# A change to a kernel

A Trainium2 kernel in raw Bass. Each change is traced through the code before it is run; then its result is given, and at the end why.

## The inputs

From the reference program:

~~~python
kernel_name = 'mk_flamingo_gated_d1_seqx_r2_5f55a1'
~~~

The reference program's inputs, by name, type and shape:

~~~text
x: float32 [8, 512, 512]
ctx_1024: float32 [8, 512, 512]
g_xattn: float32 [1]
g_ffn: float32 [1]
L0_xattn_wqg: float32 [512]
L0_xattn_bqg: float32 [512]
L0_xattn_wkg: float32 [512]
L0_xattn_bkg: float32 [512]
L0_xattn_wvg: float32 [512]
L0_xattn_bvg: float32 [512]
L0_xattn_wql: float32 [512]
L0_xattn_bql: float32 [512]
L0_xattn_wkl: float32 [512]
L0_xattn_bkl: float32 [512]
L0_xattn_wvl: float32 [512]
L0_xattn_bvl: float32 [512]
L0_xattn_wp: float32 [512]
L0_xattn_bp: float32 [512]
L0_ffn_w1: float32 [2048, 512]
L0_ffn_b1: float32 [2048]
L0_ffn_w2: float32 [512, 2048]
L0_ffn_b2: float32 [512]
~~~

## The kernel

This version passes the check below. Parts that the changes do not touch are left out, as marked.

~~~python
from contextlib import ExitStack
import concourse.bass as bass
from concourse import mybir
P = 128
F32 = mybir.dt.float32
BF16 = mybir.dt.bfloat16
ALU = mybir.AluOpType
ACT = mybir.ActivationFunctionType
AX = mybir.AxisListType
RMAX = bass.bass_isa.ReduceOp.max
EPS = 1e-5
QP = 127.0
MIN_RANGE = 1e-6
MAGIC = 12582912.0
def gated_xattn_ffn(nc, x, ctx, ctxT, gates, cols, bp, b2, wk, bk_blocks, wk_blocks, bq_rows, w1T, w2T, out):
    B, N, D = x.shape
    HID = w1T.shape[1]
    NH = D // P
    NT = N // P
    KH = HID // P
    T = B * NT
    SCALE = float(D) ** -0.5
    PIECES = 8
    PW = NH * HID // PIECES
    SLOTS = 3
    CH = 4
    CW = KH // CH * N
# ... lines 28 to 34 left out
    w2_v = w2T.rearrange("(q k p) n -> q p k n", p=P, q=PIECES)
    spill = nc.dram_tensor("spilled_hidden", (SPILLED * CH, P, CW), F32, kind="Internal").ap()
    with ExitStack() as es:
        def sb(name, shape, dt):
            return es.enter_context(nc.sbuf_tensor(name, shape, dt))
        def sem(name):
            return es.enter_context(nc.semaphore(name))
        X = sb("X", [P, B, NT, D], F32)
        w1q = sb("w1q", [P, NH * HID], BF16)
        w2q = sb("w2q", [P, KH * D], BF16)
        ring = sb("ring", [P, SLOTS * CH, CW], F32)
        mid = sb("mid", [P, 3072], F32)
        ident = sb("ident", [P, P], F32)
        identb = sb("identb", [P, P], BF16)
        colv = sb("colv", [P, 9 * NH + KH], F32)
        tg = sb("tg", [P, 2], F32)
        st = sb("st", [P, NT, 6], F32)
        ln = sb("ln", [P, 5, NT], F32)
        ve1 = sb("ve1", [P, NT], F32)
        nmean1 = sb("nmean1", [P, NT], F32)
        rstd1 = sb("rstd1", [P, NT], F32)
        nmr1 = sb("nmr1", [P, NT], F32)
        half = sb("half", [P, T], F32)
# ... lines 58 to 63 stand in the diff
        Z = sb("Z", [P, 2 * NH], F32)
        rZ = sb("rZ", [P, 2 * NH], F32)
        rw = sb("rw", [P, 2 * NH], F32)
        sums = sb("sums", [P, T], F32)
        nmean = sb("nmean", [P, T], F32)
        ssq = sb("ssq", [P, T], F32)
        mxd = sb("mxd", [P, T], F32)
        rstd = sb("rstd", [P, T], F32)
        hmax = sb("hmax", [P, B * CH], F32)
        bias1 = sb("bias1", [P, KH], F32)
        sc = sb("sc", [P, 24], F32)
        (W1MAX, W1ALL, SW1, ISW1, W2MAX, W2ALL, SW2, ISW2, XMAX, XALL, XROOT, SX, ISX, S1,
         HMAX, HALL, SH, ISH, S2, PHALF) = (sc[:, i:i + 1] for i in range(20))
        w1max4, w2max4 = hmax[:, 0:4], hmax[:, 4:8]
# ... lines 78 to 85 left out
        q_sb = cut(NT * D).rearrange("p (i h d) -> p i h d", i=NT, h=NH)
        sq_sb = cut(NT * D).rearrange("p (i d) -> p i d", i=NT)
        S_sb = cut(2 * D).rearrange("p (j e) -> p j e", e=P)
        E_sb = cut(2 * D).rearrange("p (j e) -> p j e", e=P)
        dg_sb = cut(2 * D).rearrange("p (j e) -> p j e", e=P)
        M_sb = cut(D).rearrange("p (h e) -> p h e", h=NH)
        L_sb = cut(P)
        ones = cut(P)
        sel = cut(40)
        w_stage = flat[:, 2 * CH * CW:]
        w2f = w2q[:, :].bitcast(F32)
        Tn_sb = w2f[:, 0:1024].rearrange("p (j e) -> p j e", e=P)
        W2o = w2f[:, 1024:2048].rearrange("p (j e) -> p j e", e=P)
        bvb = w2f[:, 2048:3072].rearrange("p (j e) -> p j e", e=P)
        c_sb = w2f[:, 3072:3584]
        Tl_sb = w2f[:, 3584:4096].rearrange("p (h e) -> p h e", h=NH)
        wk_rows = w2f[:, 0:1024].rearrange("p (j e) -> p j e", e=P)
        Rh = mid[:, 0:1024]
        wkm = mid[:, 1024:2048]
        ksum = mid[:, 2048:2560].rearrange("p (h e) -> p h e", h=NH)
        bpt = mid[:, 2560:3072]
        xqT = mid[:, :].bitcast(BF16).rearrange("p (s k n) -> p s k n", s=SLOTS, k=NH)
        b2t = mid[:, 0:512]
        hq = w1q[:, :].rearrange("p (c k n) -> p c k n", c=CH, n=N)
        WQ, BQ, WV, BV = \
            [[colv[:, (4 * g + c) * NH:(4 * g + c + 1) * NH] for g in range(2)] for c in range(4)]
        WP = colv[:, 8 * NH:9 * NH]
# ... lines 113 to 120 stand in the diff
        O_BANK = [5, 6, 7, 5]
        psX = PS[:, 4:6, :].bitcast(BF16).rearrange("p a (k n) -> p (a k) n", n=N)
        cols_in, gates_in, wk_in, bp_in, blocks_in, b2_in = (sem(n) for n in
            ("cols_in", "gates_in", "wk_in", "bp_in", "blocks_in", "b2_in"))
        x_in = [sem(f"x_in{s}") for s in range(2)]
        k_in = [sem(f"k_in{s}") for s in range(2)]
        cT_in = [sem(f"cT_in{s}") for s in range(2)]
        w1_in = sem("w1_in")
        w2_in = sem("w2_in")
        zeroed = sem("zeroed")
        ident_ready = sem("ident_ready")
        consts = sem("consts")
        tanh_ready = sem("tanh_ready")
        setup = sem("setup")
        bn_done, ln_step, ln1_done, pow_done, nmr_done = (sem(n) for n in
            ("bn_done", "ln_step", "ln1_done", "pow_done", "nmr_done"))
        q_done, ks_step, g_done, sk_done, rh_done = (sem(n) for n in
            ("q_done", "ks_step", "g_done", "sk_done", "rh_done"))
        a_step, aT_done, L_done, r_done = (sem(n) for n in ("a_step", "aT_done", "L_done", "r_done"))
        gw_done, s_done, nb_done, exp_done = (sem(n) for n in ("gw_done", "s_done", "nb_done", "exp_done"))
        rz_done, rw_done, dg_done, t_done, tn_done, tl_done = (sem(n) for n in
            ("rz_done", "rw_done", "dg_done", "t_done", "tn_done", "tl_done"))
# ... lines 143 to 148 stand in the diff
        xs_step, xs_pow, scales = (sem(n) for n in ("xs_step", "xs_pow", "scales"))
        y_done, xq_done, xT_done, xqT_done = (sem(n) for n in ("y_done", "xq_done", "xT_done", "xqT_done"))
        h_done, gelu_done, hm_done = (sem(n) for n in ("h_done", "gelu_done", "hm_done"))
        spilled = [sem(f"spilled{s}") for s in range(SLOTS)]
        back_in = [[sem(f"back_in{s}_{c}") for c in range(CH)] for s in range(SLOTS)]
        hs_step, hscale = sem("hs_step"), sem("hscale")
        b2_done, xb_done, hy_done, hq_done = (sem(n) for n in ("b2_done", "xb_done", "hy_done", "hq_done"))
        hq_used = [sem(f"hq_used{c}") for c in range(CH)]
# ... lines 157 to 168 stand in the diff
                    body(SLOTS * j + s, s, j, False)
            for g in range(B // SLOTS * SLOTS, B):
                body(g, g % SLOTS, g // SLOTS, g == B - 1)
        def positions(eng, body):
            with eng.Fori(0, 2) as j:
                for k in range(SLOTS):
                    body(SLOTS * j + k, j * -SPILLED + (SPILLED + k), (SPILLED + k) % SLOTS, j,
                         j if k % 2 == 0 else j * -1 + 1)
            for p in range(2 * SLOTS, B):
                body(p, (p + SPILLED) % B, (p + SPILLED) % SLOTS, p // SLOTS, p % 2)
# ... lines 179 to 208 stand in the diff
                    sp.dma_start(spill[g * CH + c], ring[:, (g % SLOTS) * CH + c, :]).then_inc(spilled[g % SLOTS], 16)
            for p in range(B):
                if p + SLOTS < B:
                    g, s = (p + SLOTS + SPILLED) % B, (p + SPILLED) % SLOTS
                    for c in range(CH):
                        sp.wait_ge(hq_done, CH * p + c + 1)
                        if p == 0 and c == 0:
                            for n in range(SLOTS):
                                sp.wait_ge(spilled[n], 16 * CH * len(range(n, SPILLED, SLOTS)))
                        sp.dma_start(ring[:, s * CH + c, :], spill[g * CH + c]).then_inc(back_in[s][c], 16)
                if p >= 1:
                    g = (p - 1 + SPILLED) % B
                    sp.wait_ge(out_done, NT * (p + 1))
                    sp.dma_start(out_v[g], X[:, g, :, :]).then_inc(stored, 16)
            g = (B - 1 + SPILLED) % B
            for i in range(NT):
                sp.wait_ge(out_done, NT * B + i + 1)
                sp.dma_start(out_v[g, :, i, :], X[:, g, i, :]).then_inc(stored, 16)
            sp.wait_ge(stored, 16 * (B - 1 + NT))
        @block.gpsimd
        def _(pool):
            nc.gpsimd.memset(ident[:, :], 0.0).then_inc(zeroed, 1)
            nc.gpsimd.memset(L_sb[0:40, :], 0.0).then_inc(zeroed, 1)
            nc.gpsimd.memset(Rh[0:40, :], 0.0).then_inc(zeroed, 1)
            nc.gpsimd.memset(sel[:, 0:32], 0.0)
            nc.gpsimd.memset(sel[:, 32:40], 1.0)
            nc.gpsimd.memset(ones, 1.0)
            nc.gpsimd.memset(half[:, :], -0.5)
            nc.gpsimd.memset(PHALF, 0.5)
            for s in range(2):
                nc.gpsimd.memset(k_sb[s][:, :, :, P:HEAD], 1.0).then_inc(consts, 1)
# ... lines 240 to 290 stand in the diff
            pool.wait_ge(mxd_done, B)
            for n, q in enumerate((3, 2, 0, 1)):
                w = w_stage[:, q * CW:(q + 1) * CW]
                nc.gpsimd.tensor_scalar(w, w, ISW2, MAGIC, ALU.mult, ALU.add).then_inc(w2y_done, 1)
                pool.wait_ge(w2y_done, n + 1)
                nc.gpsimd.tensor_scalar(w2q[:, q * CW:(q + 1) * CW], w, -MAGIC, 1.0,
                                        ALU.add, ALU.mult).then_inc(w2q_done, 1)
            pool.wait_ge(hs_step, 1)
            nc.gpsimd.partition_all_reduce(HALL, HMAX, P, RMAX).then_inc(h_all, 1)
            pool.wait_ge(b2_done, 1)
            def position(p, g, s, turn, par):
                xg = X[:, g, :, :]
                nc.gpsimd.tensor_tensor(xg, xg, b2t.rearrange("p (i d) -> p i d", i=1).to_broadcast([P, NT, D]),
                                        ALU.add).then_inc(xb_done, 1)
            positions(pool, position)
        @block.scalar
        def _(act):
            act.dma_start(colv[:, :], cols).then_inc(cols_in, 16)
            act.dma_start(tg[:, :], gates.to_broadcast([P, 2])).then_inc(gates_in, 16)
            act.dma_start(wk_rows.rearrange("p j e -> p (j e)"), wk.to_broadcast([P, 2 * D])).then_inc(wk_in, 16)
            act.dma_start(bpt, bp.to_broadcast([P, D])).then_inc(bp_in, 16)
            act.wait_ge(zeroed, 3)
            act.dma_start(Rh[0:8, :], bk_blocks).then_inc(blocks_in, 16)
            act.dma_start(wkm[32:40, :], wk_blocks).then_inc(blocks_in, 16)
# ... lines 315 to 364 stand in the diff
                act.wait_ge(spilled[s], 16 * CH * turn)
                for h in range(KH):
                    c = h // (KH // CH)
                    if h == 0 and s == 0:
                        act.wait_ge(hm_done, CH * SLOTS * turn)
                    if h == 0 and s > 0:
                        act.wait_ge(hm_done, (turn * SLOTS) * CH)
# ... lines 372 to 374 left out
                    nc.scalar.activation(ring[:, s * CH + c, (h % CH) * N:(h % CH + 1) * N], PS[:, h % 4, :], ACT.Gelu,
                                         scale=S1, bias=bias1[:, h:h + 1]).then_inc(gelu_done, 1)
            groups(act, group)
            act.wait_ge(h_done, KH * B)
            act.dma_start(b2t, b2.to_broadcast([P, D])).then_inc(b2_in, 16)
            act.wait_ge(hscale, 1)
            def position(p, g, s, turn, par):
                for c in range(CH):
                    act.wait_ge(back_in[s][c], 16 * turn)
                    r = ring[:, s * CH + c, :]
                    nc.scalar.activation(r, r, ACT.Copy, scale=ISH, bias=MAGIC).then_inc(hy_done, 1)
            positions(act, position)
        @block.vector
        def _(dve):
# ... lines 389 to 393 left out
            for g in range(2):
                for h in range(NH):
                    j = NH * g + h
                    V.tensor_scalar(W2o[:, j, :], wk_rows[:, j, :], WQ[g][:, h:h + 1], None, ALU.mult)
                    V.tensor_scalar(bvb[:, j, :], ones, BV[g][:, h:h + 1], None, ALU.mult)
                V.tensor_scalar(nbq[:, NH * g:NH * g + NH], BQ[g], float(N), None, ALU.mult)
            dve.wait_ge(tanh_ready, 1)
            for g in range(2):
                V.tensor_scalar(wp2[:, NH * g:NH * g + NH], WP, 2.0, tg[:, 0:1], ALU.mult, ALU.mult)
            dve.wait_ge(bp_in, 16)
            V.tensor_scalar(bpt, bpt, tg[:, 0:1], None, ALU.mult)
            dve.wait_ge(ident_ready, 1)
            V.tensor_copy(identb[:, :], ident[:, :]).then_inc(setup, 1)
            def statistics(b, s):
# ... lines 408 to 414 stand in the diff
                V.tensor_tensor(ln[:, 2], st[:, :, 2], st[:, :, 5], ALU.add).then_inc(ln_step, 1)
                dve.wait_ge(ln_step, 5 * b + 3)
                V.tensor_tensor(ln[:, 3], ln[:, 1], ln[:, 1], ALU.mult).then_inc(ln_step, 1)
                V.tensor_scalar(ln[:, 4], ln[:, 2], 1.0 / D, EPS, ALU.mult, ALU.add).then_inc(ln_step, 1)
                V.tensor_scalar(nmean1[:, :], ln[:, 0], -0.5, None, ALU.mult).then_inc(ln1_done, 1)
                dve.wait_ge(ln_step, 5 * b + 5)
# ... lines 421 to 443 stand in the diff
                for j in range(2 * NH):
                    V.tensor_tensor_reduce(S_sb[:, j, :], S_sb[:, j, :], psR[:, j, :], 1.0, -3.0e38, ALU.add, ALU.max,
                                           mx[:, j:j + 1]).then_inc(s_done, 1)
                dve.wait_ge(s_done, 8 * b + 8)
                V.tensor_scalar(nb[:, :], mx[:, :], -SCALE, None, ALU.mult).then_inc(nb_done, 1)
# ... lines 449 to 502 stand in the diff
            dve.wait_ge(mxd_done, B)
            dve.wait_ge(xs_step, 2)
            V.tensor_tensor(mxd[:, :], mxd[:, :], sums[:, :], ALU.mult).then_inc(xs_step, 1)
            dve.wait_ge(xs_step, 3)
            V.tensor_reduce(XMAX, mxd[:, :], AX.X, ALU.max).then_inc(xs_step, 1)
            def w2_max(k):
                dve.wait_ge(w2_in, 16 * PIECES)
                V.tensor_reduce(w2max4[:, k:k + 1], w_stage[:, k * CW:(k + 1) * CW], AX.X, ALU.max,
# ... lines 511 to 517 stand in the diff
            V.tensor_tensor(S1, SX, SW1, ALU.mult).then_inc(xs_step, 1)
            dve.wait_ge(xs_step, 7)
            V.tensor_scalar(rstd[:, :], rstd[:, :], ISX, None, ALU.mult).then_inc(xs_step, 1)
            V.tensor_scalar(bias1[:, :], B1, S1, None, ALU.mult).then_inc(scales, 1)
            def quantise_x(g, s, turn):
                if not (isinstance(g, int) and g == 0):
                    dve.wait_ge(spilled[s], 16 * CH * turn)
                if s == 2:
                    dve.wait_ge(w2q_done, 2)
                dve.wait_ge(xs_step, 8)
                yt = ring[:, s * CH + 3, :].rearrange("p (i d) -> p i d", i=NT)
                xq = ring[:, s * CH + 2, 0:CW // 2].bitcast(BF16)
                for i in range(NT):
                    V.tensor_scalar(yt[:, i, :], X[:, g, i, :],
                                    nmean[:, bass.ds(4 * g + i, 1)], rstd[:, bass.ds(4 * g + i, 1)],
                                    ALU.add, ALU.mult).then_inc(y_done, 1)
                dve.wait_ge(y_done, 4 * g + 4)
                V.tensor_scalar(xq, yt.rearrange("p i d -> p (i d)"), MAGIC, MAGIC, ALU.add,
                                ALU.subtract).then_inc(xq_done, 1)
# ... lines 537 to 539 left out
            def group_max(g, s, c):
                dve.wait_ge(gelu_done, KH * g + (c + 1) * KH // CH)
                V.tensor_reduce(hmax[:, bass.ds(CH * g + c, 1)], ring[:, s * CH + c, :], AX.X, ALU.max,
                                apply_absolute_value=True).then_inc(hm_done, 1)
# ... lines 544 to 548 left out
            V.tensor_reduce(W2MAX, w2max4, AX.X, ALU.max).then_inc(w2_step, 1)
            dve.wait_ge(w2_all, 1)
            V.tensor_scalar(SW2, W2ALL, MIN_RANGE, 1.0 / QP, ALU.max, ALU.mult).then_inc(w2_step, 1)
            dve.wait_ge(w2_step, 6)
            V.reciprocal(ISW2, SW2).then_inc(w2_step, 1)
# ... lines 554 to 563 left out
            dve.wait_ge(hm_done, B * CH)
            V.tensor_reduce(HMAX, hmax[:, :], AX.X, ALU.max).then_inc(hs_step, 1)
            dve.wait_ge(h_all, 1)
            V.tensor_scalar(SH, HALL, MIN_RANGE, 1.0 / QP, ALU.max, ALU.mult).then_inc(hs_step, 1)
            dve.wait_ge(hs_step, 2)
            V.reciprocal(ISH, SH).then_inc(hscale, 1)
            V.scalar_tensor_tensor(S2, SH, SW2, tg[:, 1:2], ALU.mult, ALU.mult).then_inc(hs_step, 1)
            dve.wait_ge(hs_step, 3)
            dve.wait_ge(b2_in, 16)
            V.tensor_scalar(b2t, b2t, S2, None, ALU.mult).then_inc(b2_done, 1)
            def finish(p, g, par):
                dve.wait_ge(xb_done, p + 1)
                dve.wait_ge(hq_used[CH - 1], p + 1)
                for i in range(NT):
                    xi = X[:, g, i, :]
                    V.scalar_tensor_tensor(xi, PS[:, par * NT + i, :], S2, xi,
                                           ALU.mult, ALU.add).then_inc(out_done, 1)
            def chunk(p, s, c):
                dve.wait_ge(hy_done, CH * p + c + 1)
                dve.wait_ge(hq_used[c], p)
                V.tensor_scalar(hq[:, c].rearrange("p k n -> p (k n)"), ring[:, s * CH + c, :], MAGIC, None,
# ... lines 585 to 587 left out
            def position(p, g, s, turn, par):
                chunk(p, s, CH - 1)
                if not (isinstance(p, int) and p == B - 1):
                    for c in range(CH - 1):
                        chunk(p + 1, (s + 1) % SLOTS, c)
                finish(p, g, par)
            positions(dve, position)
        @block.tensor
# ... lines 596 to 655 stand in the diff
                xq = ring[:, s * CH + 2, 0:CW // 2].bitcast(BF16).rearrange("p (i k d) -> p i k d", i=NT, k=NH)
                for k in range(NH):
                    for i in range(NT):
                        mm = nc.tensor.transpose(psX[:, k, i * P:(i + 1) * P], xq[:, i, k, :], identb[:, :])
                mm.then_inc(xT_done, 1)
            w1v = w1q[:, :].rearrange("p (k n) -> p k n", k=NH)
            pe.wait_ge(w1q_done, PIECES)
            transposes(0, 0)
            def group(g, s, turn, last):
                pe.wait_ge(xqT_done, g + 1)
                for h in range(KH):
                    if h == 3 * KH // 4 and not last:
# ... lines 668 to 672 left out
                    for k in range(NH):
                        mm = nc.tensor.matmul(PS[:, h % 4, :], w1v[:, k, h * P:(h + 1) * P], xqT[:, s, k, :],
                                              start=(k == 0), stop=(k == NH - 1))
                    mm.then_inc(h_done, 1)
# ... lines 677 to 679 left out
            pe.wait_ge(gelu_done, KH * B)
            def position(p, g, s, turn, par):
                pe.wait_ge(out_done, NT * p)
                for c in range(CH):
                    pe.wait_ge(hq_done, CH * p + c + 1)
                    for k in range(KH // CH):
                        kk = c * (KH // CH) + k
                        for i in range(NT):
                            mm = nc.tensor.matmul(PS[:, par * NT + i, :],
                                                  hq[:, c, k, i * P:(i + 1) * P], w2v[:, kk, :],
                                                  start=(kk == 0), stop=(kk == KH - 1))
                    mm.then_inc(hq_used[c], 1)
            positions(pe, position)
_OUT = ((8, 512, 512), "float32")
def kernel(**inputs):
# ... lines 695 to 699 left out
    B, N, D = v["x"].shape
    NH = D // P
# ... lines 702 to 734 left out
~~~

## The check

Each version is built for the chip and then run in the instruction-level simulator with its race detector on. The run must end, and the outputs must be finite and agree with the reference within bounds. A version can fail by a data race, a semaphore race, a deadlock, NaN or inf, wrong values, a read of memory that it has not written, or a refusal by the build. The simulator fills memory that was never written with NaN and refuses most reads of bytes that still belong to an earlier tile. The race detector takes semaphore waits and drains, with what follows from them, as order. Queue order serves between TensorE's matmuls and transposes, except in the row-tile case below; on another engine it does not order a compute instruction's write after an earlier compute instruction's read, whatever the distance. It also counts as data races, when nothing orders them, two engines on one PSUM bank and 32-partition quadrant, reads included; two matmuls from different row tiles of one tiling mode into one bank and quadrant; and two Pool instructions in which different Q7 cores both read or both write the same 16 partitions, the cores being counted from each operand's start partition. A wait on an engine's compute instruction covers its earlier compute instructions. Most reads of SBUF or PSUM bytes last written under another tensor's name are refused, padding included.

## Change 1, to the kernel above

~~~diff
--- before.py
+++ after.py
@@ -58,6 +58,7 @@
         acol = sb("acol", [P, 2 * NH], F32)
         nbq = sb("nbq", [P, 2 * NH], F32)
         wp2 = sb("wp2", [P, 2 * NH], F32)
+        pfence = sb("pfence", [P, 1], F32)
         fence = sb("fence", [P, 1], F32)
         mx = sb("mx", [P, 2 * NH], F32)
         nb = sb("nb", [P, 2 * NH], F32)
@@ -113,8 +114,8 @@
         B1 = colv[:, 9 * NH:9 * NH + KH]
         PS = es.enter_context(nc.psum_tensor("PS", [P, 8, 512], F32))
         psG = PS[:, 0:2, 0:2 * HEAD].rearrange("p a (h e) -> p a h e", h=2)
-        psR = PS[:, 2:4, :].rearrange("p a (h e) -> p (a h) e", e=P)
-        psT = psR
+        psR = PS[:, 0:2, :].rearrange("p a (h e) -> p (a h) e", e=P)
+        psT = PS[:, 2:4, :].rearrange("p a (h e) -> p (a h) e", e=P)
         psK = PS[0:40, 4, :]
         psA = PS[0:8, 4, 0:P]
         psC = PS[:, 4, :]
@@ -143,6 +144,7 @@
         m_done, c_done, csb_done, xc_done = (sem(n) for n in ("m_done", "c_done", "csb_done", "xc_done"))
         o_done, x2_done, nm_done, sq_done, mxd_done = (sem(n) for n in
             ("o_done", "x2_done", "nm_done", "sq_done", "mxd_done"))
+        fence_done, ve_done, rstd_done = (sem(n) for n in ("fence_done", "ve_done", "rstd_done"))
         w1_step, w1y_done, w1q_done = (sem(n) for n in ("w1_step", "w1y_done", "w1q_done"))
         w1_all, w2_all, x_all, h_all = (sem(n) for n in ("w1_all", "w2_all", "x_all", "h_all"))
         w2_step, w2y_done, w2q_done = (sem(n) for n in ("w2_step", "w2y_done", "w2q_done"))
@@ -157,12 +159,19 @@
         out_done, stored = sem("out_done"), sem("stored")
         def loads(b, s):
             return (b - s) * 8 + 16
-        def batches(eng, body):
-            body(0, 0, True, False)
-            with eng.Fori(0, (B - 2) // 2) as j:
-                body(2 * j + 1, 1, False, False)
-                body(2 * j + 2, 0, False, False)
-            body(B - 1, 1, False, True)
+        def on(b):
+            return not isinstance(b, int) or 0 <= b < B
+        def wait(eng, semaphore, n):
+            if not isinstance(n, int) or n > 0:
+                eng.wait_ge(semaphore, n)
+        def steps(eng, body):
+            for b in range(-2, 2):
+                body(b, b % 2)
+            with eng.Fori(0, (B - 4) // 2) as j:
+                for s in range(2):
+                    body(2 * j + 2 + s, s)
+            for b in range(B - 2, B + 2):
+                body(b, b % 2)
         def groups(eng, body):
             with eng.Fori(0, B // SLOTS) as j:
                 for s in range(SLOTS):
@@ -179,30 +188,45 @@
         block = es.enter_context(nc.Block())
         @block.sync
         def _(sp):
-            def load(b, s):
+            def load_x(b, s):
                 sp.dma_start(X[:, b, :, :], x_v[b]).then_inc(x_in[s], 16)
+            def load_k(b, s):
+                wait(sp, g_done, b - 1)
+                wait(sp, ks_step, 3 * (b - 1))
                 sp.dma_start(k_sb[s][:, :, :, 0:P],
                              ctx_v[b].rearrange("p i (h e) -> p i h e", h=NH)).then_inc(k_in[s], 16)
+            def load_cT(b, s):
+                wait(sp, o_done, 4 * (b - 1))
                 sp.dma_start(cT_sb[s], ctxT[b]).then_inc(cT_in[s], 16)
-            load(0, 0)
-            load(1, 1)
+            def load_w2(q):
+                sp.wait_ge(w1q_done, q + 1)
+                sp.dma_start(w_stage[:, bass.ds(q * PW, PW)].rearrange("p (k n) -> p k n", n=D),
+                             w2_v[q]).then_inc(w2_in, 16)
+            load_x(0, 0)
+            load_k(0, 0)
+            load_x(1, 1)
+            load_k(1, 1)
+            load_cT(0, 0)
             for k in range(NH):
                 sp.dma_start(w_stage.rearrange("p (k a n) -> p k a n", k=NH, n=PW)[:, k], w1_v[:, k]).then_inc(w1_in, 16)
-            def next_batch(b, s):
-                sp.wait_ge(g_done, b + 1)
-                sp.wait_ge(ks_step, 3 * b + 3)
-                sp.wait_ge(o_done, 4 * b + 4)
-                load(b + 2, s)
-                sp.wait_ge(w1q_done, b + 1)
-                sp.dma_start(w_stage[:, bass.ds(b * PW, PW)].rearrange("p (k n) -> p k n", n=D),
-                             w2_v[b]).then_inc(w2_in, 16)
-            with sp.Fori(0, (B - 2) // 2) as j:
-                next_batch(2 * j, 0)
-                next_batch(2 * j + 1, 1)
+            load_cT(1, 1)
+            load_x(2, 0)
+            load_k(2, 0)
+            load_x(3, 1)
+            def refill(b, s):
+                load_cT(b, s)
+                if on(b + 1):
+                    load_k(b + 1, 1 - s)
+                if on(b + 2):
+                    load_x(b + 2, s)
+                load_w2(b - 2)
+            with sp.Fori(0, (B - 4) // 2) as j:
+                for s in range(2):
+                    refill(2 * j + 2 + s, s)
             for b in range(B - 2, B):
-                sp.wait_ge(w1q_done, b + 1)
-                sp.dma_start(w_stage[:, b * PW:(b + 1) * PW].rearrange("p (k n) -> p k n", n=D),
-                             w2_v[b]).then_inc(w2_in, 16)
+                refill(b, b % 2)
+            for q in range(B - 2, B):
+                load_w2(q)
             for g in range(SPILLED):
                 for c in range(CH):
                     sp.wait_ge(gelu_done, KH * g + (c + 1) * KH // CH)
@@ -240,51 +264,56 @@
             pool.wait_ge(zeroed, 3)
             nc.gpsimd.affine_select(out=ident[:, :], in_=ident[:, :], compare_op=ALU.not_equal, fill=1.0, base=0,
                                     pattern=[[-1, P]], channel_multiplier=1).then_inc(ident_ready, 1)
-            def weights_free(b):
-                pool.wait_ge(t_done, b)
+            def diagonals(b):
+                wait(pool, t_done, b)
                 pool.wait_ge(rw_done, b + 1)
-            def stage1(b, s):
-                pool.wait_ge(ln1_done, b * 2 + 2)
-                pool.wait_ge(q_done, 4 * b)
+                nc.gpsimd.tensor_tensor(pfence[:, :], half[:, 0:1], half[:, 0:1], ALU.add).then_inc(fence_done, 1)
+                for j in range(2 * NH):
+                    nc.gpsimd.tensor_scalar(dg_sb[:, j, :], ident[:, :], rw[:, j:j + 1], 1.0,
+                                            ALU.mult, ALU.mult).then_inc(dg_done, 1)
+            def add_row(b):
+                pool.wait_ge(csb_done, b + 1)
+                nc.gpsimd.tensor_tensor(X[:, b, :, :], X[:, b, :, :],
+                                        c_sb.rearrange("p (i d) -> p i d", i=1).to_broadcast([P, NT, D]),
+                                        ALU.add).then_inc(xc_done, 1)
+            def rstd_x(b):
+                pool.wait_ge(ln1_done, 2 * b + 2)
+                wait(pool, q_done, 4 * b)
+                wait(pool, fence_done, b - 1)
                 nc.gpsimd.tensor_tensor(rstd1[:, :], ve1[:, :], half[:, 0:NT], ALU.pow).then_inc(pow_done, 1)
                 pool.wait_ge(pow_done, b + 1)
-                if not (isinstance(b, int) and b == 0):
-                    weights_free(b - 1)
                 nc.gpsimd.tensor_tensor(nmr1[:, :], nmean1[:, :], rstd1[:, :], ALU.mult).then_inc(nmr_done, 1)
             def key_sum(b, s):
                 pool.wait_ge(k_in[s], loads(b, s))
-                pool.wait_ge(sk_done, b)
+                wait(pool, sk_done, b)
                 k = k_sb[s]
                 nc.gpsimd.tensor_tensor(ksum, k[:, 0, :, 0:P], k[:, 1, :, 0:P], ALU.add).then_inc(ks_step, 1)
                 for i in range(2, NT):
                     pool.wait_ge(ks_step, 3 * b + i - 1)
                     nc.gpsimd.tensor_tensor(ksum, ksum, k[:, i, :, 0:P], ALU.add).then_inc(ks_step, 1)
-            stage1(0, 0)
-            key_sum(0, 0)
-            pool.wait_ge(ident_ready, 1)
-            pool.wait_ge(w1_step, 5)
-            nc.gpsimd.partition_all_reduce(W1ALL, W1MAX, P, RMAX).then_inc(w1_all, 1)
-            def batch(b, s, first, last):
-                if not last:
-                    stage1(b + 1, 1 - s)
-                if last:
-                    weights_free(b)
-                for j in range(2 * NH):
-                    nc.gpsimd.tensor_scalar(dg_sb[:, j, :], ident[:, :], rw[:, j:j + 1], 1.0,
-                                            ALU.mult, ALU.mult).then_inc(dg_done, 1)
-                if not last:
-                    key_sum(b + 1, 1 - s)
-                pool.wait_ge(csb_done, b + 1)
-                nc.gpsimd.tensor_tensor(X[:, b, :, :],
-                                        X[:, b, :, :],
-                                        c_sb.rearrange("p (i d) -> p i d", i=1).to_broadcast([P, NT, D]),
-                                        ALU.add).then_inc(xc_done, 1)
-            batches(pool, batch)
+            def rstd_out(b):
+                pool.wait_ge(ve_done, b + 1)
+                nc.gpsimd.tensor_tensor(rstd[:, bass.ds(4 * b, 4)], ssq[:, bass.ds(4 * b, 4)], half[:, 0:4],
+                                        ALU.pow).then_inc(rstd_done, 1)
+            def step(b, s):
+                if on(b):
+                    diagonals(b)
+                if on(b - 1):
+                    add_row(b - 1)
+                if on(b + 2):
+                    rstd_x(b + 2)
+                    key_sum(b + 2, s)
+                if isinstance(b, int) and b == -1:
+                    pool.wait_ge(ident_ready, 1)
+                    pool.wait_ge(w1_step, 5)
+                    nc.gpsimd.partition_all_reduce(W1ALL, W1MAX, P, RMAX).then_inc(w1_all, 1)
+                if on(b - 2):
+                    rstd_out(b - 2)
+            steps(pool, step)
             pool.wait_ge(xs_step, 4)
             nc.gpsimd.partition_all_reduce(XALL, XMAX, P, RMAX).then_inc(x_all, 1)
             pool.wait_ge(x_all, 1)
             nc.gpsimd.tensor_tensor(XROOT, XALL, PHALF, ALU.pow).then_inc(xs_pow, 1)
-            nc.gpsimd.tensor_tensor(rstd[:, :], ssq[:, :], half[:, :], ALU.pow).then_inc(xs_pow, 1)
             pool.wait_ge(w2_step, 5)
             nc.gpsimd.partition_all_reduce(W2ALL, W2MAX, P, RMAX).then_inc(w2_all, 1)
             pool.wait_ge(w2_step, 7)
@@ -315,50 +344,62 @@
             act.dma_start(L_sb[32:40, :], bq_rows).then_inc(blocks_in, 16)
             act.wait_ge(gates_in, 16)
             nc.scalar.activation(tg[:, :], tg[:, :], ACT.Tanh).then_inc(tanh_ready, 1)
-            def normalise(b, s):
+            def squares(b):
+                wait(act, mxd_done, b)
+                act.wait_ge(nm_done, b + 1)
+                for i in range(NT):
+                    nc.scalar.activation(sq_sb[:, i, :], X[:, b, i, :], ACT.Square,
+                                         bias=nmean[:, bass.ds(4 * b + i, 1)],
+                                         accum_out=ssq[:, bass.ds(4 * b + i, 1)]).then_inc(sq_done, 1)
+            def quantise_w1(q):
+                w = w_stage[:, bass.ds(q * PW, PW)]
+                nc.scalar.activation(w, w, ACT.Copy, scale=ISW1, bias=MAGIC).then_inc(w1y_done, 1)
+                act.wait_ge(w1y_done, q + 1)
+                nc.scalar.activation(w1q[:, bass.ds(q * PW, PW)], w, ACT.Copy, bias=-MAGIC).then_inc(w1q_done, 1)
+            def weights_out(b):
+                wait(act, c_done, b)
+                wait(act, m_done, 4 * b)
+                act.wait_ge(t_done, b + 1)
+                nc.scalar.activation(Tn_sb[:, 0:NH, :], psT[:, 0:NH, :], ACT.Copy).then_inc(tn_done, 1)
+            def local_out(b):
+                for h in range(NH):
+                    nc.scalar.activation(Tl_sb[:, h, :], psT[:, NH + h, :], ACT.Copy,
+                                         scale=WV[1][:, h:h + 1]).then_inc(tl_done, 1)
+                nc.scalar.activation(Tn_sb[:, NH:, :], psT[:, NH:, :], ACT.Copy).then_inc(tn_done, 1)
+            def left_rows(b):
+                act.wait_ge(aT_done, b + 1)
+                wait(act, r_done, b)
+                nc.scalar.activation(L_sb[0:8, :], psA, ACT.Copy).then_inc(L_done, 1)
+            def normalise(b):
                 act.wait_ge(nmr_done, b + 1)
-                act.wait_ge(g_done, b)
+                wait(act, g_done, b)
                 for i in range(NT):
-                    nc.scalar.activation(q_sb[:, i].rearrange("p h d -> p (h d)"),
-                                         X[:, b, i, :], ACT.Identity,
+                    nc.scalar.activation(q_sb[:, i].rearrange("p h d -> p (h d)"), X[:, b, i, :], ACT.Identity,
                                          scale=rstd1[:, i:i + 1], bias=nmr1[:, i:i + 1]).then_inc(q_done, 1)
-            def softmax(b):
-                act.wait_ge(aT_done, b + 1)
-                act.wait_ge(r_done, b)
-                nc.scalar.activation(L_sb[0:8, :], psA, ACT.Copy).then_inc(L_done, 1)
-                act.wait_ge(t_done, b)
+            def exponentials(b):
+                wait(act, t_done, b)
+                wait(act, rz_done, b)
                 act.wait_ge(nb_done, b + 1)
                 for j in range(2 * NH):
                     nc.scalar.activation(E_sb[:, j, :], S_sb[:, j, :], ACT.Exp, scale=SCALE, bias=nb[:, j:j + 1],
                                          accum_out=Z[:, j:j + 1]).then_inc(exp_done, 1)
-            normalise(0, 0)
-            softmax(0)
-            def batch(b, s, first, last):
-                if not last:
-                    normalise(b + 1, 1 - s)
-                act.wait_ge(c_done, b)
-                act.wait_ge(m_done, 4 * b)
-                act.wait_ge(t_done, b + 1)
-                nc.scalar.activation(Tn_sb[:, 0:NH, :], psT[:, 0:NH, :], ACT.Copy).then_inc(tn_done, 1)
-                for h in range(NH):
-                    nc.scalar.activation(Tl_sb[:, h, :], psT[:, NH + h, :], ACT.Copy,
-                                         scale=WV[1][:, h:h + 1]).then_inc(tl_done, 1)
-                nc.scalar.activation(Tn_sb[:, NH:, :], psT[:, NH:, :], ACT.Copy).then_inc(tn_done, 1)
-                if not last:
-                    softmax(b + 1)
-                for i in range(NT):
-                    act.wait_ge(mxd_done, b)
-                    act.wait_ge(nm_done, 4 * b + i + 1)
-                    nc.scalar.activation(sq_sb[:, i, :], X[:, b, i, :], ACT.Square,
-                                         bias=nmean[:, bass.ds(4 * b + i, 1)],
-                                         accum_out=ssq[:, bass.ds(4 * b + i, 1)]).then_inc(sq_done, 1)
-                if first:
-                    act.wait_ge(w1_step, 7)
-                w = w_stage[:, bass.ds(b * PW, PW)]
-                nc.scalar.activation(w, w, ACT.Copy, scale=ISW1, bias=MAGIC).then_inc(w1y_done, 1)
-                act.wait_ge(w1y_done, b + 1)
-                nc.scalar.activation(w1q[:, bass.ds(b * PW, PW)], w, ACT.Copy, bias=-MAGIC).then_inc(w1q_done, 1)
-            batches(act, batch)
+            def step(b, s):
+                if on(b - 2):
+                    squares(b - 2)
+                if on(b):
+                    if isinstance(b, int) and b == 0:
+                        act.wait_ge(w1_step, 7)
+                    quantise_w1(b)
+                    weights_out(b)
+                if on(b + 1):
+                    left_rows(b + 1)
+                if on(b):
+                    local_out(b)
+                if on(b + 2):
+                    normalise(b + 2)
+                if on(b + 1):
+                    exponentials(b + 1)
+            steps(act, step)
             act.wait_ge(t_done, B)
             act.wait_ge(scales, 1)
             def group(g, s, turn, last):
@@ -408,7 +449,7 @@
                 dve.wait_ge(x_in[s], loads(b, s))
                 for i in range(NT):
                     V.bn_stats(st[:, i, :], X[:, b, i, :]).then_inc(bn_done, 1)
-                dve.wait_ge(nmr_done, b)
+                wait(dve, nmr_done, b)
                 dve.wait_ge(bn_done, 4 * b + 4)
                 V.tensor_tensor(ln[:, 0], st[:, :, 1], st[:, :, 4], ALU.add).then_inc(ln_step, 1)
                 V.tensor_tensor(ln[:, 1], st[:, :, 1], st[:, :, 4], ALU.subtract).then_inc(ln_step, 1)
@@ -421,23 +462,26 @@
                 V.scalar_tensor_tensor(ve1[:, :], ln[:, 3], 0.25, ln[:, 4], ALU.mult, ALU.add).then_inc(ln1_done, 1)
             def key_rows(b):
                 dve.wait_ge(sk_done, b + 1)
-                dve.wait_ge(r_done, b)
+                wait(dve, r_done, b)
                 V.tensor_tensor(Rh[32:40, :].rearrange("p (a n) -> p a n", a=2),
                                 PS[32:40, 4:5, :].to_broadcast([8, 2, D]),
                                 wkm[32:40, :].rearrange("p (a n) -> p a n", a=2), ALU.mult).then_inc(rh_done, 1)
-            def scores(b):
+            def columns(b):
                 dve.wait_ge(g_done, b + 1)
+                wait(dve, aT_done, b)
                 for g in range(2):
                     V.tensor_tensor(acol[:, NH * g:NH * g + NH].rearrange("p (a h) -> p a h", a=2), psG[:, :, :, P],
                                     WQ[g].rearrange("p (a h) -> p a h", a=2), ALU.mult).then_inc(a_step, 1)
                 dve.wait_ge(a_step, 3 * b + 2)
                 V.tensor_tensor(acol[:, :], acol[:, :], nbq[:, :], ALU.add).then_inc(a_step, 1)
-                dve.wait_ge(exp_done, 8 * b)
+            def products(b):
+                wait(dve, exp_done, 8 * b)
                 for g in range(2):
                     V.tensor_tensor(S_sb[:, NH * g:NH * g + NH, :].rearrange("p (a h) e -> p a h e", a=2),
                                     psG[:, :, :, 0:P],
                                     W2o[:, NH * g:NH * g + NH, :].rearrange("p (a h) e -> p a h e", a=2),
                                     ALU.mult).then_inc(gw_done, 1)
+            def scores(b):
                 dve.wait_ge(r_done, b + 1)
                 dve.wait_ge(gw_done, 3 * b + 2)
                 V.tensor_copy(fence[:, :], nbq[:, 0:1]).then_inc(gw_done, 1)
@@ -449,54 +493,72 @@
             def largest_square(b):
                 dve.wait_ge(sq_done, 4 * b + 4)
                 V.tensor_reduce(mxd[:, bass.ds(4 * b, 4)], sq_sb, AX.X, ALU.max).then_inc(mxd_done, 1)
-            statistics(0, 0)
-            key_rows(0)
-            scores(0)
-            for k in range(NH):
+                V.tensor_scalar(ssq[:, bass.ds(4 * b, 4)], ssq[:, bass.ds(4 * b, 4)], 1.0 / D, EPS,
+                                ALU.mult, ALU.add).then_inc(ve_done, 1)
+            def w1_max():
                 dve.wait_ge(w1_in, 16 * NH)
-                V.tensor_reduce(w1max4[:, k:k + 1], w_stage[:, k * HID:(k + 1) * HID], AX.X, ALU.max,
-                                apply_absolute_value=True).then_inc(w1_step, 1)
-            dve.wait_ge(w1_step, 4)
-            V.tensor_reduce(W1MAX, w1max4, AX.X, ALU.max).then_inc(w1_step, 1)
-            def batch(b, s, first, last):
+                for k in range(NH):
+                    V.tensor_reduce(w1max4[:, k:k + 1], w_stage[:, k * HID:(k + 1) * HID], AX.X, ALU.max,
+                                    apply_absolute_value=True).then_inc(w1_step, 1)
+                dve.wait_ge(w1_step, 4)
+                V.tensor_reduce(W1MAX, w1max4, AX.X, ALU.max).then_inc(w1_step, 1)
+            def w1_scale():
+                dve.wait_ge(w1_all, 1)
+                V.tensor_scalar(SW1, W1ALL, MIN_RANGE, 1.0 / QP, ALU.max, ALU.mult).then_inc(w1_step, 1)
+                dve.wait_ge(w1_step, 6)
+                V.reciprocal(ISW1, SW1).then_inc(w1_step, 1)
+            def weights(b):
                 dve.wait_ge(exp_done, 8 * b + 8)
                 V.reciprocal(rZ[:, :], Z[:, :]).then_inc(rz_done, 1)
-                dve.wait_ge(dg_done, 8 * b)
+                wait(dve, dg_done, 8 * b)
                 dve.wait_ge(rz_done, b + 1)
                 V.tensor_tensor(rw[:, :], rZ[:, :], wp2[:, :], ALU.mult).then_inc(rw_done, 1)
-                if first:
-                    dve.wait_ge(w1_all, 1)
-                    V.tensor_scalar(SW1, W1ALL, MIN_RANGE, 1.0 / QP, ALU.max, ALU.mult).then_inc(w1_step, 1)
-                    dve.wait_ge(w1_step, 6)
-                    V.reciprocal(ISW1, SW1).then_inc(w1_step, 1)
-                if not last:
-                    statistics(b + 1, 1 - s)
-                if not first:
-                    largest_square(b - 1)
-                if not last:
-                    key_rows(b + 1)
-                dve.wait_ge(o_done, 4 * b)
-                dve.wait_ge(tl_done, 4 * b + 4)
-                for h in range(NH):
-                    V.scalar_tensor_tensor(M_sb[:, h, :], psT[:, h, :], WV[0][:, h:h + 1], Tl_sb[:, h, :],
-                                           ALU.mult, ALU.add).then_inc(m_done, 1)
-                dve.wait_ge(xc_done, b)
+            def add_product(b, tiles):
+                for i in tiles:
+                    dve.wait_ge(xc_done, b + 1)
+                    dve.wait_ge(o_done, 4 * b + i + 1)
+                    V.scalar_tensor_tensor(X[:, b, i, :], PS[:, O_BANK[i], :], 1.0, X[:, b, i, :], ALU.mult, ALU.add,
+                                           accum_out=sums[:, bass.ds(4 * b + i, 1)]).then_inc(x2_done, 1)
+            def means(b):
+                dve.wait_ge(x2_done, 4 * b + 4)
+                V.tensor_scalar(nmean[:, bass.ds(4 * b, 4)], sums[:, bass.ds(4 * b, 4)],
+                                -1.0 / D, None, ALU.mult).then_inc(nm_done, 1)
+            def constant_row(b):
+                wait(dve, xc_done, b)
                 dve.wait_ge(c_done, b + 1)
                 V.tensor_tensor(c_sb, psC, bpt, ALU.add).then_inc(csb_done, 1)
-                if not last:
+            def value_weights(b):
+                wait(dve, o_done, 4 * b)
+                dve.wait_ge(tn_done, 2 * b + 2)
+                for h in range(NH):
+                    V.scalar_tensor_tensor(M_sb[:, h, :], Tn_sb[:, h, :], WV[0][:, h:h + 1], Tl_sb[:, h, :],
+                                           ALU.mult, ALU.add).then_inc(m_done, 1)
+            def step(b, s):
+                if on(b):
+                    weights(b)
+                if on(b + 2):
+                    statistics(b + 2, s)
+                if on(b + 1):
+                    columns(b + 1)
+                    key_rows(b + 1)
+                    products(b + 1)
+                if on(b - 2):
+                    largest_square(b - 2)
+                if on(b + 1):
                     scores(b + 1)
-                for i in range(NT):
-                    dve.wait_ge(xc_done, b + 1)
-                    dve.wait_ge(o_done, 4 * b + i + 1)
-                    xi = X[:, b, i, :]
-                    V.scalar_tensor_tensor(xi, PS[:, O_BANK[i], :], 1.0, xi, ALU.mult, ALU.add,
-                                           accum_out=sums[:, bass.ds(4 * b + i, 1)]).then_inc(x2_done, 1)
-                for i in range(NT):
-                    dve.wait_ge(x2_done, 4 * b + i + 1)
-                    V.tensor_scalar(nmean[:, bass.ds(4 * b + i, 1)], sums[:, bass.ds(4 * b + i, 1)],
-                                    -1.0 / D, None, ALU.mult).then_inc(nm_done, 1)
-            batches(dve, batch)
-            largest_square(B - 1)
+                if on(b - 1):
+                    add_product(b - 1, range(NT - 1))
+                if on(b):
+                    constant_row(b)
+                if on(b - 1):
+                    add_product(b - 1, range(NT - 1, NT))
+                    means(b - 1)
+                if on(b):
+                    value_weights(b)
+                if isinstance(b, int) and b == -1:
+                    w1_max()
+                    w1_scale()
+            steps(dve, step)
             V.tensor_scalar(ssq[:, :], ssq[:, :], 1.0 / D, EPS, ALU.mult, ALU.add).then_inc(xs_step, 1)
             dve.wait_ge(xs_step, 1)
             V.reciprocal(sums[:, :], ssq[:, :]).then_inc(xs_step, 1)
@@ -511,7 +573,8 @@
                                 apply_absolute_value=True).then_inc(w2_step, 1)
             w2_max(0)
             w2_max(1)
-            dve.wait_ge(xs_pow, 2)
+            dve.wait_ge(xs_pow, 1)
+            dve.wait_ge(rstd_done, B)
             V.tensor_scalar(SX, XROOT, MIN_RANGE, 1.0 / QP, ALU.max, ALU.mult).then_inc(xs_step, 1)
             dve.wait_ge(xs_step, 5)
             V.reciprocal(ISX, SX).then_inc(xs_step, 1)
@@ -596,60 +659,74 @@
         def _(pe):
             pe.wait_ge(setup, 1)
             pe.wait_ge(blocks_in, 48)
-            def grams(b, s):
-                pe.wait_ge(csb_done, b - 1) if not isinstance(b, int) or b > 0 else None
-                pe.wait_ge(ks_step, 3 * b + 3)
-                nc.tensor.matmul(psK, sel, ksum.rearrange("p h e -> p (h e)"), start=True, stop=True).then_inc(sk_done, 1)
+            def gram(b, s):
                 pe.wait_ge(k_in[s], loads(b, s))
-                pe.wait_ge(gw_done, 3 * b)
+                wait(pe, s_done, 8 * b)
                 pe.wait_ge(q_done, 4 * b + 4)
                 for h in range(NH):
                     for i in range(NT):
                         mm = nc.tensor.matmul(psG[:, h // 2, h % 2, :], q_sb[:, i, h, :], k_sb[s][:, i, h, :],
                                               start=(i == 0), stop=(i == NT - 1))
                 mm.then_inc(g_done, 1)
-            def rank_terms(b):
+            def key_sums(b):
+                wait(pe, csb_done, b - 1)
+                pe.wait_ge(ks_step, 3 * b + 3)
+                nc.tensor.matmul(psK, sel, ksum.rearrange("p h e -> p (h e)"), start=True, stop=True).then_inc(sk_done, 1)
+            def normalised(b):
+                pe.wait_ge(dg_done, 8 * b + 8)
+                wait(pe, tn_done, 2 * b)
+                for j in range(2 * NH):
+                    mm = nc.tensor.matmul(psT[:, j, :], E_sb[:, j, :], dg_sb[:, j, :], start=True, stop=True)
+                mm.then_inc(t_done, 1)
+            def turn_columns(b):
                 pe.wait_ge(rh_done, b + 1)
                 pe.wait_ge(a_step, 3 * b + 3)
                 nc.tensor.transpose(psA, acol[:, :], ident[:, :]).then_inc(aT_done, 1)
+            def rank_terms(b):
                 pe.wait_ge(L_done, b + 1)
-                pe.wait_ge(m_done, 4 * b)
+                pe.wait_ge(gw_done, 3 * b + 2)
                 for g in range(2):
-                    mm = nc.tensor.matmul(PS[:, 2 + g, :], L_sb[0:40, :], Rh[0:40, g * D:(g + 1) * D],
+                    mm = nc.tensor.matmul(PS[:, g, :], L_sb[0:40, :], Rh[0:40, g * D:(g + 1) * D],
                                           start=True, stop=True)
                 mm.then_inc(r_done, 1)
-            grams(0, 0)
-            rank_terms(0)
-            def batch(b, s, first, last):
-                pe.wait_ge(dg_done, 8 * b + 8)
-                for j in range(2 * NH):
-                    mm = nc.tensor.matmul(psT[:, j, :], E_sb[:, j, :], dg_sb[:, j, :], start=True, stop=True)
-                mm.then_inc(t_done, 1)
-                if not last:
-                    grams(b + 1, 1 - s)
+            def constant_row(b):
                 pe.wait_ge(tn_done, 2 * b + 2)
-                if not last:
-                    pe.wait_ge(rh_done, b + 2)
                 for h in range(NH):
                     for g in range(2):
                         mm = nc.tensor.matmul(psC[:, h * P:(h + 1) * P], bvb[:, NH * g + h, :],
                                               Tn_sb[:, NH * g + h, :], start=(g == 0), stop=(g == 1))
                 mm.then_inc(c_done, 1)
-                if not last:
-                    pe.wait_ge(csb_done, b + 1)
-                    rank_terms(b + 1)
+            def value_product(b, s, tiles):
                 pe.wait_ge(cT_in[s], loads(b, s))
                 pe.wait_ge(m_done, 4 * b + 4)
-                for i in range(NT):
+                for i in tiles:
                     if i == 0:
-                        pe.wait_ge(x2_done, 4 * b)
+                        wait(pe, x2_done, 4 * b)
                     if i == 3:
                         pe.wait_ge(x2_done, 4 * b + 1)
                     for h in range(NH):
                         mm = nc.tensor.matmul(PS[:, O_BANK[i], h * P:(h + 1) * P], cT_sb[s][:, h, i, :], M_sb[:, h, :],
                                               start=True, stop=True)
                     mm.then_inc(o_done, 1)
-            batches(pe, batch)
+            def step(b, s):
+                if on(b + 1):
+                    gram(b + 1, 1 - s)
+                    key_sums(b + 1)
+                if on(b):
+                    normalised(b)
+                if on(b + 1):
+                    turn_columns(b + 1)
+                if on(b - 1):
+                    value_product(b - 1, 1 - s, range(1))
+                if on(b + 1):
+                    rank_terms(b + 1)
+                if on(b - 1):
+                    value_product(b - 1, 1 - s, range(1, NT - 1))
+                if on(b):
+                    constant_row(b)
+                if on(b - 1):
+                    value_product(b - 1, 1 - s, range(NT - 1, NT))
+            steps(pe, step)
             def transposes(g, s):
                 pe.wait_ge(xqT_done, g)
                 pe.wait_ge(xq_done, g + 1)
~~~

### Trace

1. The hunks in order.
- `pfence` [P,1] F32 is added to SBUF.
- `psR` moves to PSUM banks 0-1 (shared with `psG`); `psT` stays in 2-3.
- Semaphores `fence_done`, `ve_done`, `rstd_done` are added.
- `batches` becomes `steps`, b = -2..9, with guards `on` and `wait`.
- SP: loads are split into `load_x`, `load_k`, `load_cT`, `load_w2`, with a new prologue and `refill`; semaphores `x_in`, `k_in`, `cT_in`, `w2_in`.
- Pool: `diagonals`, `add_row`, `rstd_x`, `key_sum`, `rstd_out` (reads `ssq`, writes `rstd`); the single `rstd` pow is removed.
- ACT: `squares`, `quantise_w1`, `weights_out`, `local_out`, `left_rows`, `normalise`, `exponentials`.
- DVE: the `nmr_done` wait in `statistics` becomes guarded; `columns` and `products` are split; `largest_square` also scales `ssq`; `value_weights` reads `Tn_sb` instead of `psT`.
- DVE tail: `xs_pow` 2 becomes 1 plus `rstd_done` B.
- PE: `gram`, `key_sums`, `normalised`, `turn_columns`, `rank_terms`, `constant_row`, `value_product`.

2. `pfence` adds 4 bytes of data. It is written by a Pool add of `half` to itself, and `half` is written by the Pool memset. The operands are SBUF, legal for Pool. Three more semaphores are small against the 256 on the core, of which some are reserved. Nothing here fails.

3. Step indexing, B = 8. Unrolled b = -2..1, then `Fori(0, 2)` gives b = 2,3 and 4,5, then b = 6..9. With j = 1, s = 1, b = 5. Parity matches `b % 2`. Each engine covers every batch once.

4. PSUM banks 0-1: does `rank_terms` overwrite `psG` before it is read? `rank_terms(b)` waits `gw_done` 3b+2, which are both products, and `turn_columns(b)` waited `a_step` 3b+3, which covers the column reads. `gram(b)` waits `s_done` 8b, the last read of `psR`. For b = 1 that is 8. Closed by `wait(pe, s_done, 8 * b)`.

5. Banks 2-3: `normalised(b)` waits `tn_done` 2b, both copies of the previous batch, and that covers the `Tl_sb` reads. `value_weights` no longer reads PSUM; its `tn_done` 2b+2 covers the earlier `Tl_sb` writes on ACT too. `weights_out(b)` waits `m_done` 4b before rewriting `Tn_sb`. Closed.

6. Bank 4: `key_sums(1)` comes after `turn_columns(0)` and `rank_terms(0)`, which waited `L_done` 1. `constant_row(0)` writes after `rank_terms(1)` waited `L_done` 2, with `rh_done` 2 taken in `turn_columns(1)`. `key_sums(2)` waits `csb_done` 1. Closed.

7. Deadlock in the first steps? Step -2: SP loads x0, DVE `statistics(0)`, Pool `rstd_x(0)`, ACT `normalise(0)`. Step -1: PE `gram(0)` gets `q_done` 4; DVE `columns`, `key_rows`, `products` raise `a_step` 3, `rh_done` 1, `gw_done` 2; ACT `left_rows(0)` raises `L_done` 1; PE raises `r_done` 1; DVE `scores(0)` goes on. Pool `key_sum(1)` needs `sk_done` 1, already issued by PE, then reduces W1 after `w1_step` 5. Step 1: DVE `add_product(0, 0..2)` needs `xc_done` 1, behind `diagonals(1)`, whose `rw_done` 2 comes from `weights(1)` at the head of the step. PE tile 3 waits `x2_done` 1, which DVE gives before its `constant_row(1)`. No cycle.

8. SP prologue: which increments can meet each wait? In issue order:
`load_x(0, 0)`, `load_k(0, 0)`, `load_x(1, 1)`, `load_k(1, 1)`, `load_cT(0, 0)`, four w1 loads, `load_cT(1, 1)`, `load_x(2, 0)`, `load_k(2, 0)`, `load_x(3, 1)`.
`load_x` has no wait. In `load_k(0)` and `load_k(1)` the values are at most 0, and `wait` skips them; `load_cT(0)` and `load_cT(1)` likewise. So SP reaches `load_x(2, 0)` without having waited on anything.

9. Both `load_x(0, 0)` and `load_x(2, 0)` do `.then_inc(x_in[0], 16)`. DVE's `statistics(0, 0)` does `dve.wait_ge(x_in[s], loads(b, s))` = 16. With both in flight the 16 can be made of increments of x0 and x2. The Trainium skill's DMA page says each engine posts +1 on its own and that two DMAs in flight on one semaphore can pass the wait early; same-queue issue is no order. Does something else order it? The old code loaded batch 2 after `g_done` 1, which follows DVE's wait on x0. The new order puts `load_x(2, 0)` before `load_k(2, 0)`, the first SP wait. Nothing closes it.

10. `load_x(3, 1)` follows `g_done` 1 and `ks_step` 3. Neither depends on `statistics(1, 1)`: `gram(0)` needs `q_done` 4 only. So the wait for 16 on `x_in[1]` is exposed too.

11. Later loads: `refill(2)` issues `load_x(4, 0)` after `o_done` 4, which needs `m_done` 4 from DVE step 0, after `statistics(2, 0)`. Ordered. `load_k(2, 0)` waits `g_done` 1 and `ks_step` 3, past both waiters on `k_in[0]`. `load_cT(2)` waits `o_done` 4. These close; only the prologue x loads fail.

12. The `ssq` path. `largest_square(7)` now scales `ssq[:, 28:32]`, raising `ve_done` 8. The next DVE instruction is the unchanged `V.tensor_scalar(ssq[:, :], ssq[:, :], 1.0 / D, EPS, ...)`. DVE never waits `ve_done`, so this is a read after write without order; the skill's Vector page says the DRAIN does not make that safe. Pool's `rstd_out(7)` reads the same columns while DVE rewrites them, and `rstd_done` B is waited on only later. That is a data race.

13. The same line also scales twice: `sums` is then about 512 times too large, and the SX root about 22 times. That would coarsen the quantised x, a wrong-value fault behind the race.

14. Ranking. The semaphore race on `x_in[0]` exists on every schedule and sits at the first x wait of the kernel. The `ssq` data race is as certain but comes at the tail of the attention phase; wrong scaling comes later still. An early pass of the x wait would also leave X reads unordered with the DMA, so a data-race report is the main alternative. The forecast is a semaphore race on `x_in`.

Verdict before the run: it fails with a semaphore race (chance of passing: 3 in 100).

### Result

The version failed with a semaphore race.

~~~text
SemaphoreRace: DVE (I-1425) waits for semaphore $106 x_in0 >= 16, which can be met by SP (I-52) (incremented it to 16) and also by SP (I-62) (incremented it to 32): on hardware the wait may pass after either.
~~~

## Trying a fix

Steps 8 to 10 found the reported race: `x_in0` reaches 16 from I-52, `load_x(0, 0)`, and 32 with I-62, `load_x(2, 0)`, while I-1425 waits for 16. `bn_done` 4 and 8 order both prologue reloads after their waits. Steps 12 and 13 found the `ssq` fault, mended here too.

~~~diff
--- before.py
+++ after.py
@@ -211,6 +211,8 @@
                 sp.dma_start(w_stage.rearrange("p (k a n) -> p k a n", k=NH, n=PW)[:, k], w1_v[:, k]).then_inc(w1_in, 16)
             load_cT(1, 1)
+            sp.wait_ge(bn_done, 4)
             load_x(2, 0)
             load_k(2, 0)
+            sp.wait_ge(bn_done, 8)
             load_x(3, 1)
             def refill(b, s):
@@ -560,7 +562,8 @@
                     w1_scale()
             steps(dve, step)
-            V.tensor_scalar(ssq[:, :], ssq[:, :], 1.0 / D, EPS, ALU.mult, ALU.add).then_inc(xs_step, 1)
+            dve.wait_ge(ve_done, B)
+            V.reciprocal(sums[:, 0:T // 2], ssq[:, 0:T // 2]).then_inc(xs_step, 1)
             dve.wait_ge(xs_step, 1)
-            V.reciprocal(sums[:, :], ssq[:, :]).then_inc(xs_step, 1)
+            V.reciprocal(sums[:, T // 2:T], ssq[:, T // 2:T]).then_inc(xs_step, 1)
             dve.wait_ge(mxd_done, B)
             dve.wait_ge(xs_step, 2)
~~~

Each `bn_done` increment follows the DVE wait on `x_in`, so the reloads come after it. `statistics(0, 0)` and `statistics(1, 1)` need nothing that SP issues later, so no cycle forms. The tail waits for `ve_done` B, no longer rewrites or rescales `ssq`, and its two half reciprocals keep every `xs_step` count. The remaining risk is an ordering fault in the reordered steps that the early stop hid, or one resting on left-out lines. Chance of passing: 82 in 100.

The patched version passed the check.

The pass confirms that both prologue `x_in` counts and the tail of the `ssq` path are now ordered; it tested the two hunks together, and the patched version was not run on a chip. The patch cures the fault. It gives up issuing `load_x(2, 0)` before batch 0's `bn_stats` are done, and `load_x(3, 1)` before batch 1's. `load_x(2, 0)` could instead have gone behind `load_k(2, 0)`, whose `g_done` 1 follows DVE's first x wait.

## Why change 1 failed

The message names the wait and the two loads that can meet it. The rule behind it is in the Trainium skill's DMA page: the engines of a DMA post their increments independently, so two DMAs in flight on one semaphore can fill each other's count. An increment left out of a wait's count is safe when it is ordered after the wait or after the increments that were counted.

Before the change, `next_batch` waited for `g_done` before its `load`. For batch 2 that follows `q_done` 4, `nmr_done` 1 and `ln1_done` 2, hence DVE's x wait. Batch 3's load had `o_done` 8 before it, which is past `statistics(1, 1)`.

A chip would be exposed too: batch 0 statistics could read stale X. Not run there.

The trace in hindsight. The forecast was right. Steps 8 and 9 decided it, and the message settles step 9. Step 10's twin on `x_in[1]` is not named by the message, but the code supports it. Its words "`gram(0)` needs `q_done` 4 only" are too strong, since `gram(0)` also waits for `k_in[0]`; that wait does not depend on `statistics(1, 1)` either, so the conclusion stands. The `ssq` race and double scaling of steps 12 and 13 were not reached by this result, and no run showed them alone. The patched version has neither, since the second scaling is gone and `dve.wait_ge(ve_done, B)` stands before the reciprocals.

To carry over. When a change moves DMA loads earlier in a prologue, check for each semaphore on which a wait leaves the second load out of its count that the second load on it is issued only after something that follows the consumer's wait for the first, or after the first load's full count.
